# A change to a kernel

A Trainium2 kernel in raw Bass. Each change is traced through the code before it is run; then its result is given, and at the end why.

## The inputs

From the reference program:

~~~python
kernel_name = 'mk_decoder_postln_d2_seqx_r8_f0df78'
~~~

The reference program's inputs, by name, type and shape:

~~~text
x: float32 [8, 128, 512]
ctx_4096: float32 [8, 128, 512]
L0_attn_W_in: float32 [2048, 512]
L0_attn_conv_w: float32 [1024, 4]
L0_attn_conv_b: float32 [1024]
L0_attn_W_x: float32 [64, 1024]
L0_attn_W_dt: float32 [1024, 32]
L0_attn_b_dt: float32 [1024]
L0_attn_A_log: float32 [1024, 16]
L0_attn_D: float32 [1024]
L0_attn_W_out: float32 [512, 1024]
L0_ffn_qweight: int32 [512, 512]
L0_ffn_scales: float32 [512, 8]
L0_ffn_zeros: float32 [512, 8]
L0_ffn_lora_A: float32 [16, 512]
L0_ffn_lora_B: float32 [512, 16]
L0_ffn_bias: float32 [512]
L1_attn_Win: float32 [64, 512]
L1_attn_bin: float32 [64]
L1_attn_ln1_w: float32 [4, 64]
L1_attn_ln1_b: float32 [4, 64]
L1_attn_phz_re: float32 [4, 64]
L1_attn_phz_im: float32 [4, 64]
L1_attn_lc_re: float32 [4, 64]
L1_attn_lc_im: float32 [4, 64]
L1_attn_sc_lin: float32 [4, 64]
L1_attn_ln2_w: float32 [4, 64]
L1_attn_ln2_b: float32 [4, 64]
L1_attn_W1: float32 [4, 256, 64]
L1_attn_b1: float32 [4, 256]
L1_attn_W2: float32 [4, 64, 256]
L1_attn_b2: float32 [4, 64]
L1_attn_lnl_w: float32 [64]
L1_attn_lnl_b: float32 [64]
L1_attn_Wout: float32 [512, 64]
L1_attn_bout: float32 [512]
L1_xattn_Wq: float32 [512, 4096]
L1_xattn_bq: float32 [4096]
L1_xattn_Wkv: float32 [512, 2048]
L1_xattn_bkv: float32 [2048]
L1_xattn_Wo: float32 [4096, 512]
L1_xattn_bo: float32 [512]
L1_ffn_route_w: float32 [8, 512]
L1_ffn_A: float32 [8, 16, 512]
L1_ffn_Bw: float32 [8, 512, 16]
~~~

## The kernel

This version passes the check below. Parts that the changes do not touch are left out, as marked.

~~~python
from contextlib import ExitStack
import numpy as np
import concourse.bass as bass
from concourse import mybir
F32 = mybir.dt.float32
F32R = mybir.dt.float32r
I32 = mybir.dt.int32
U32 = mybir.dt.uint32
ALU = mybir.AluOpType
ACT = mybir.ActivationFunctionType
AX = mybir.AxisListType
P = 128
B = 8
L = 128
D = 512
KD = D // P
HB = B // 2
HT = HB * L
DI = 1024
MD = DI // P
NS = 16
NG = 2
GS = NS // NG
MP = MD // 2
RK = 32
SSM = RK + 2 * NS
CV = 4
DEPTH, DIM, DFF = 4, 64, 256
GP = 4
NR = 2 * MP * NS
OUT_AT = 86
ROUTED_FROM = 40
UNITS = []
# ... lines 34 to 37 left out
WORD = []
# ... lines 39 to 41 left out
FIRST = [min(n for n, u in enumerate(UNITS) if u[0] == i) for i in WORD]
LAST = [max(n for n, u in enumerate(UNITS) if u[0] == i) for i in WORD]
WSLOT = {i: p for p, i in enumerate(WORD)}
UNIT_OF = {u: n for n, u in enumerate(UNITS)}
BACK = 25
KVL = 8
KV_EMPTY = (1 + 1 * KVL + 5, 1 + 2 * KVL + 5)
NKV, GQ = 8, 4
TOPK = int(2 * np.log(L))
BIG = 3.0e38
SQ = float(1.0 / np.sqrt(128.0))
_COLS = [("convw", MD * CV), ("convb", MD), ("bdt", MD), ("alog", MD * NS), ("dskip", MD),
# ... lines 54 to 57 left out
COL = {}
# ... lines 59 to 62 left out
NPAR = _at
_ROWS = [("fbias", D), ("bout", D), ("bo", D), ("bin", DIM), ("b2", DEPTH * DIM), ("scl", DEPTH * DIM)]
ROW = {}
# ... lines 66 to 69 left out
NROW = _at
FOUR = ["q", "k_swap", "c_re", "c_im", "w_re", "w_im", "v_re", "v_im", "o_rr", "o_ii", "o_ri", "o_ir"]
# ... lines 72 to 106 left out
def decoder_kernel(nc, xT, xtok, ctxT, ctxtok, par, rows, four, win, wx, wdt, wout, qw, sc, ze,
                   loraA, loraBT, dwin, dw1, dw2, dwout, wq, wk, wv, wo, ra, bwT, out):
    scratch = nc.dram_tensor("bc_scratch", [2, NS, HT], F32, kind="Internal").ap()
    with ExitStack() as ctx:
        def sb(name, shape, dt=F32):
            return ctx.enter_context(nc.sbuf_tensor(name, shape, dt))
        names = {}
        def sem(name):
            names[name] = ctx.enter_context(nc.semaphore(name))
            return names[name]
        KB = 256
        with nc.sbuf_tensor("arena", [P, 172 * KB], F32) as arena, \
                nc.sbuf_tensor("x_tok", [P, B, D], F32) as x_tok, nc.sbuf_tensor("row", [P, NROW], F32) as row:
            pass
        with nc.sbuf_tensor("gap0", [P, 64 * KB], F32), nc.sbuf_tensor("x_split", [P, 16 * KB], F32R) as x_split, \
                nc.sbuf_tensor("gap1", [P, 16 * KB], F32), nc.sbuf_tensor("o_split", [P, 12 * KB], F32R) as o_split, \
                nc.sbuf_tensor("gap2", [P, 20 * KB], F32), nc.sbuf_tensor("w_split", [P, 44 * KB], F32R) as w_split:
            pass
        with nc.sbuf_tensor("gap3", [P, 48 * KB], F32), nc.sbuf_tensor("win_split", [P, 16 * KB], F32R) as win_split, \
                nc.sbuf_tensor("gap4", [P, 100 * KB], F32), nc.sbuf_tensor("in_split", [P, 32 * KB], F32R) as in_split:
            pass
        with nc.sbuf_tensor("gap5", [P, 56 * KB], F32), nc.sbuf_tensor("qw_sb", [P, 1, D], I32) as qw_sb:
            pass
        sb("arena_space", [P, 172 * KB + B * D + NROW])
        def part(at, size, parts=P):
            return arena[0:parts, int(at * KB):int(at * KB) + size]
# ... lines 133 to 138 left out
        halfneg = sb("halfneg", [P, 16])
        def pc(name):
            a, b = COL[name]
            return prm[:, a:b]
        def rw(name):
            a, b = ROW[name]
            return row[:, a:b]
        ident = pc("ident")
        psum = ctx.enter_context(nc.psum_tensor("psum", [P, 8 * 512], F32))
        bank = [psum[:, i * 512:(i + 1) * 512] for i in range(8)]
# ... lines 149 to 173 left out
        sp_w = part(128, GP * HT).rearrange("p (m t) -> p m t", m=GP)
        sp_r = part(136, GP * HT).rearrange("p (m t) -> p m t", m=GP)
        dtu = part(144, 4 * HT).rearrange("p (s n) -> p s n", s=4)
        wdt_sb = part(152, DI, RK)
        dt = part(156, MD * HT).rearrange("p (m t) -> p m t", m=MD)
        wout_sb = part(64, MD * D).rearrange("p (k n) -> p k n", k=MD)
        ssmT = sb("ssmT", [SSM, 2, HT])
# ... lines 181 to 224 left out
        KT = part(0, NKV * B * L).rearrange("p (g n) -> p g n", g=NKV)
        V = part(32, B * NKV * P).rearrange("p (b n) -> p b n", b=B)
# ... lines 227 to 247 left out
        ls = {n: sem(n) for n in (
# ... lines 249 to 255 left out
            "inproj", "in_evac", "conv_done", "u_done", "xp_done", "ssm_sq", "ssm_ve", "ssm_rs", "ssm_norm",
            "ssmT_done", "ssmT_sb", "dt_proj", "dt_abs", "dt_exp", "dt_relu", "dt_w0", "dt_w", "dt_base", "dt_ln", "skip_done",
            "dt_done", "dtu_done", "dA_done", "bu_done", "scan_done", "h_turned", "h_act", "h_dve", "skip_used", "ysum", "y_done",
            "wout_done",
# ... lines 260 to 266 left out
            "kv_ps", "kv_sb", "q_ps", "q_sb", "s_ps", "p_es", "p_exp", "p_norm", "t_ps", "t_sb",
            "av_ps", "o_sb", "op_ps",
            "r_ps", "r_wh", "wh_ps", "whT_done", "rf_ps",
        )}
        S = type("S", (), ls)
        block = ctx.enter_context(nc.Block())
        def lnc(stage, b):
            if stage == 4 and b >= HB:
                return stage * B + HB + b + 1
            if stage == 5 and b < HB:
                return stage * B - HB + b + 1
            return stage * B + b + 1
        def by_dve(k, c):
            return c == 1 and k % 8 == 3
        def weighed(k, c):
            if by_dve(k, c):
                return S.h_dve, k // 8 + 1
            return S.h_act, 2 * k - (k + 4) // 8 + c + 1
        def routed_at(s):
            at = s - ROUTED_FROM
            if 0 <= at < 4 * HB:
                return [(at // 4, at % 4, 2)]
            at = s - (2 * NKV * HB + 1)
            return [(HB + at - k, k, ((at % 2), 2, 3, 4 + at - k)[k]) for k in (3, 2, 1, 0) if 0 <= at - k < HB]
        SLOTS = 2 * NKV * HB + 8
        @block.sync
        def _(sp):
            def load(dst, src, s):
                sp.dma_start(dst, src).then_inc(s, 16)
# ... lines 296 to 303 left out
            for p in range(2, 16):
# ... lines 305 to 307 left out
                if p == 5:
                    load(wx_sb, wx, S.wx_in)
                    load(wdt_sb, wdt, S.wx_in)
            for h in range(2):
                sp.wait_ge(S.ssmT_sb, h + 1)
                sp.dma_start(scratch[h], ssmT[RK:RK + NS, h, :]).then_inc(S.bc_out, 16)
                sp.wait_ge(S.bc_out, 16 * (h + 1))
                if h == 0:
# ... lines 316 to 322 left out
                if h == 0:
                    sp.wait_ge(S.inproj, len(UNITS))
                    load(x_tok[:, :, :], xtok, S.xtok_in)
            sp.wait_ge(S.skip_used, MD)
# ... lines 327 to 356 left out
            NT = 2 * NKV * GQ
            AHEAD = 6
# ... lines 359 to 378 left out
        def _(pe):
            mm = nc.tensor.matmul
            def mm3(o, l, r, start, stop):
                mm(o, l[0], r[0], start=start, stop=False)
                mm(o, l[0], r[1], start=False, stop=False)
                return mm(o, l[1], r[0], start=False, stop=stop)
            def in_proj(n):
                i, h = UNITS[n]
                pe.wait_ge(S.wi_lo, WSLOT[i] + 1)
                if n >= 3:
                    pe.wait_ge(S.in_evac, n - 2)
                for k in range(KD):
                    if n == 0:
                        pe.wait_ge(S.xs_lo, k + 1)
                    if n == 1:
                        pe.wait_ge(S.xs_lo1, k + 1)
                    last = mm3(bank[n % 3][:, :], [win_s[:, e, WSLOT[i] % 4, k * P:(k + 1) * P] for e in range(2)],
                               [xin[:, e, h, k, :] for e in range(2)], start=(k == 0), stop=(k == KD - 1))
                last.then_inc(S.inproj, 1)
            def ssm_proj(h):
                pe.wait_ge(S.u_done, 2 * MD - 1 + h)
                pe.wait_ge(S.wx_in, 32)
                for b in range(HB):
                    for k in range(MD):
                        last = mm(bank[3 + h][:, b * SSM:(b + 1) * SSM], u[:, h * MD + k, b * L:(b + 1) * L],
                                  wx_sb[:, k, :], start=(k == 0), stop=(k == MD - 1))
                last.then_inc(S.xp_done, 1)
            def ssm_turn(h):
                pe.wait_ge(S.ssm_norm, h + 1)
                if h:
                    pe.wait_ge(S.ssmT_sb, 1)
                for b in range(HB):
                    last = nc.tensor.transpose(bank[5][0:SSM, b * L:(b + 1) * L], ssmn[:, h, b, :], ident)
                last.then_inc(S.ssmT_done, 1)
            def dt_proj(M):
                h, m = M // MD, M % MD
                if M % MD in (0, GP):
                    pe.wait_ge(S.ssmT_sb, (1 if M == 0 else 2))
                if M >= GP:
                    pe.wait_ge(S.dt_relu, M)
                elif M >= 2:
                    pe.wait_ge(S.dt_relu, M - 1)
                mm(bank[6 + M % 2 if M < GP else 5][:, :], wdt_sb[:, m * P:(m + 1) * P], ssmT[0:RK, h, :],
                   start=True, stop=True).then_inc(S.dt_proj, 1)
            for n in range(BACK):
                in_proj(n)
            ssm_proj(0)
            in_proj(BACK)
            in_proj(BACK + 1)
            ssm_turn(0)
            for i in range(2):
                in_proj(BACK + 2 + i)
                dt_proj(2 * i)
                dt_proj(2 * i + 1)
            ssm_proj(1)
            in_proj(BACK + 4)
            in_proj(BACK + 5)
            ssm_turn(1)
            in_proj(BACK + 6)
            pe.wait_ge(S.dt_relu, GP)
            def turn_state(k, e):
                pe.wait_ge(S.scan_done, 2 * k + e + 1)
                for c in range(2):
                    if k and e == 0:
                        pe.wait_ge(*weighed(k - 1, c))
                    for b in range(2 * c, 2 * c + 2):
                        last = nc.tensor.transpose(hT[:, c, b % 2, e, :], hst[:, (2 * k + e) % 4, b * L:(b + 1) * L],
                                                   ident)
                    if e or c:
                        last.then_inc(S.h_turned, 1)
            def sum_state(k):
                n, i = k % NS, k // NS * 2
                if n == 0 and i >= 2:
                    pe.wait_ge(S.y_done, i)
                for b in range(HB):
                    if b % 2 == 0:
                        pe.wait_ge(*weighed(k, b // 2))
                    for e in range(2):
                        last = mm(bank[6 + e][:, b * L:(b + 1) * L], hTs[:, k % 2, b, e, :], ident,
                                  start=(n == 0 and b == 0), stop=(n == NS - 1 and b == HB - 1), is_transpose=True)
                last.then_inc(S.ysum, 1)
                if n in (4, 6):
                    e = (n - 4) // 2
                    pe.wait_ge(S.skip_done, i + e + 1)
                    mm(bank[6 + e][:, :], skip[:, e, :], u[:, i + e, :],
                       start=False, stop=False).then_inc(S.skip_used, 1)
            def out_proj(b, ks, bk):
                for k in ks:
                    last = mm(bank[bk][:, :], g[:, b // HB * MD + k, (b % HB) * L:(b % HB + 1) * L], wout_sb[:, k, :],
                              start=(k == 0), stop=(k == MD - 1))
                if k == MD - 1:
                    last.then_inc(S.wout_done, 1)
            for k in range(NR):
                turn_state(k, 0)
                turn_state(k, 1)
                if k:
                    sum_state(k - 1)
                w, r = k // (2 * NS), k % (2 * NS)
                if w < 3 and r in (1, 5, 9, 13):
                    dt_proj(GP * (w + 1) + r // 4)
                if k >= OUT_AT and (k - OUT_AT) % 10 < MD:
                    b, at = (k - OUT_AT) // 10, (k - OUT_AT) % 10
                    if k == OUT_AT:
                        pe.wait_ge(S.y_done, MD)
                        pe.wait_ge(S.wout_in, 16 * MD)
                        pe.wait_ge(S.dt_relu, 2 * MD)
                    if b and at == 0:
                        pe.wait_ge(S.x_sum, lnc(0, b - 1))
                    if b < HB:
                        out_proj(b, (at,), 5)
            sum_state(NR - 1)
            pe.wait_ge(S.y_done, 2 * MD)
            def spectra(b):
                if b == 0:
                    pe.wait_ge(S.ctxtok_in, 16)
                    pe.wait_ge(S.four_in, 16)
                if b >= 1:
                    pe.wait_ge(S.m12_done, b)
                mm(bank[1][:, :], fm["q"], ctx_sb[:, b, :], start=True, stop=True)
                mm(bank[2][:, :], fm["k_swap"], ctx_sb[:, b, :], start=True, stop=True).then_inc(S.kf_done, 1)
                pe.wait_ge(S.x_done, lnc(0, b))
                mm(bank[0][:, :], fm["q"], x_tok[:, b, :], start=True, stop=True).then_inc(S.qf_done, 1)
            def correlate(b):
                pe.wait_ge(S.m12_done, b + 1)
                if b >= 1:
                    pe.wait_ge(S.ee_done, b)
                for t in range(KD):
                    o = bank[3][:, t * P:(t + 1) * P]
                    mm(o, m12[:, 0, t * P:(t + 1) * P], fm["c_re"], start=True, stop=False)
                    last = mm(o, m12[:, 1, t * P:(t + 1) * P], fm["c_im"], start=False, stop=True)
                last.then_inc(S.corr, 1)
            def weights(b):
                if b >= 1:
                    pe.wait_ge(S.m4_done, b)
                else:
                    pe.wait_ge(S.x_sum, lnc(0, B - 1))
                mm(bank[5][:, :], fm["v_re"], ctx_sb[:, b, :], start=True, stop=True)
# ... lines 516 to 524 left out
            def aggregate(b):
                pe.wait_ge(S.m4_done, b + 1)
                if b >= 1:
                    pe.wait_ge(S.x_sum, lnc(1, b - 1))
                for i, k in enumerate(("o_rr", "o_ri", "o_ir", "o_ii")):
                    last = mm(bank[7][:, :], fm[k], m4[:, i, :], start=(i == 0), stop=(i == 3))
                last.then_inc(S.xat_done, 1)
# ... lines 532 to 554 left out
            def turn(stage, b, n, bk):
                pe.wait_ge(S.x_done, lnc(stage, b))
                if n >= 2:
                    pe.wait_ge(S.xT_sb, n - 1)
                for k in range(KD):
                    last = nc.tensor.transpose(bank[bk][:, k * P:(k + 1) * P], x_tok[:, b, k * P:(k + 1) * P], ident)
                last.then_inc(S.xTt, 1)
# ... lines 562 to 651 left out
            def network_out(b):
                if b % HB == 0:
                    pe.wait_ge(S.d_yT, 2 * DEPTH + b // HB + 1)
                if b >= 2:
                    pe.wait_ge(S.x_sum, lnc(3, b - 2))
                mm(bank[2 + 4 * (b % 2)][:, :], dys[0:DIM, b // HB, (b % HB) * L:(b % HB + 1) * L], dwout_sb,
                   start=True, stop=True).then_inc(S.d_out, 1)
# ... lines 659 to 661 left out
            NU = 2 * NKV
            def turn_half(h, b, bk):
                gb = h * HB + b
                pe.wait_ge(S.x_done, lnc(3, gb))
                if b >= 2:
                    pe.wait_ge(S.x4_lo, gb - 1)
                for k in range(KD):
                    last = nc.tensor.transpose(bank[bk][:, k * P:(k + 1) * P], x_tok[:, gb, k * P:(k + 1) * P], ident)
                last.then_inc(S.xTt, 1)
# ... lines 671 to 770 left out
        def _(act):
            def av(o, i, f, **k):
                return nc.scalar.activation(o, i, f, **k)
            chain = [0]
            def link(ins):
                chain[0] += 1
                ins.then_inc(S.act_chain, 1)
                act.wait_ge(S.act_chain, chain[0])
            act.wait_ge(S.par_in, 16)
            av(amat[:, :], pc("alog"), ACT.Exp).then_inc(S.amat_done, 1)
            def split_in(p):
                act.wait_ge((S.w_in0, S.w_in1, S.w_in2, S.w_in3)[p % 4], 16 * (p // 4 + 1))
                if p >= 4:
                    act.wait_ge(S.inproj, LAST[p - 4] + 1)
                av(win_s[:, 0, p % 4, :], wring[:, p % 4, :], ACT.Identity).then_inc(S.wi_hi, 1)
            def silu_u(c):
                act.wait_ge(S.conv_done, c + 1)
                av(u[:, c % 2 * MD + c // 2, :], conv[:, c % 2, :], ACT.Silu).then_inc(S.u_done, 1)
            def in_out(n):
                for p in range(4, 16):
                    if FIRST[p] - 3 == n:
                        split_in(p)
                i, h = UNITS[n]
                act.wait_ge(S.inproj, n + 1)
                if i < MD:
                    c = 2 * i + h
                    if c >= 3:
                        act.wait_ge(S.conv_done, c - 2)
                    av(xpad[:, c % 3, :, CV - 1:], bank[n % 3][:, :].rearrange("p (b t) -> p b t", b=HB),
                       ACT.Identity).then_inc(S.in_evac, 1)
                    if c >= 1:
                        silu_u(c - 1)
                else:
                    av(g[:, h * MD + i - MD, :], bank[n % 3][:, :], ACT.Silu).then_inc(S.in_evac, 1)
            for h in range(2):
# ... lines 806 to 810 left out
                split_in(2 * h + 1)
            for n in range(BACK - 1):
                in_out(n)
            silu_u(2 * MD - 1)
            in_out(BACK - 1)
            def square(h):
                act.wait_ge(S.xp_done, h + 1)
                av(ssmsq[:, h, :], bank[3 + h][:, 0:HB * SSM], ACT.Square).then_inc(S.ssm_sq, 1)
            def turned_ssm(h):
                act.wait_ge(S.ssmT_done, h + 1)
                av(ssmT[:, h, :], bank[5][0:SSM, :], ACT.Identity).then_inc(S.ssmT_sb, 1)
            def abs_dt(M):
                act.wait_ge(S.dt_proj, M + 1)
                av(dt[:, M % MD, :], bank[6 + M % 2 if M < GP else 5][:, :], ACT.Abs,
                   bias=pc("bdt")[:, M % MD:M % MD + 1]).then_inc(S.dt_abs, 1)
            def exp_dt(M):
                act.wait_ge(S.dt_abs, M + 1)
                av(dt[:, M % MD, :], dt[:, M % MD, :], ACT.Exp, scale=-1.0).then_inc(S.dt_exp, 1)
            def ln_dt(M):
                act.wait_ge(S.dt_w, M + 1)
                av(sp_w[:, M % GP, :], sp_w[:, M % GP, :], ACT.Ln).then_inc(S.dt_ln, 1)
            square(0)
            in_out(BACK)
            in_out(BACK + 1)
            turned_ssm(0)
            for i in range(2):
                in_out(BACK + 2 + i)
                abs_dt(2 * i)
                abs_dt(2 * i + 1)
            for M in range(GP):
                exp_dt(M)
            square(1)
            for M in range(GP):
                ln_dt(M)
            in_out(BACK + 4)
            in_out(BACK + 5)
            turned_ssm(1)
            in_out(BACK + 6)
            act.wait_ge(S.zero_done, 1)
            act.wait_ge(S.in_evac, len(UNITS))
            av(psum[:, 0:3 * HT].rearrange("p (s t) -> p s t", t=L)[:, :, 0:1], zeros[:, :].unsqueeze(2), ACT.Identity)
            def decay(i):
                k, e = i // 2, i % 2
                M, n = k // NS * 2 + e, k % NS
                if n == 0:
                    act.wait_ge(S.dt_done, M + 1)
                if i >= 3:
                    act.wait_ge(S.scan_done, i - 2)
                c = M % MD * NS + n
                av(dA[:, i % 3, :].rearrange("p (b t) -> p b t", b=HB)[:, :, 1:],
                   dt[:, M % MD, :].rearrange("p (b t) -> p b t", b=HB)[:, :, 1:],
                   ACT.Exp, scale=amat[:, c:c + 1]).then_inc(S.dA_done, 1)
            def skip_of(M):
                if M >= 2:
                    act.wait_ge(S.skip_used, M - 1)
                av(skip[:, M % 2, :], ident, ACT.Identity,
                   scale=pc("dskip")[:, M % MD:M % MD + 1]).then_inc(S.skip_done, 1)
            def weigh(k):
                for c in range(2):
                    if by_dve(k, c):
                        continue
                    act.wait_ge(S.h_turned, 3 * k + 2 + c)
                    if k >= 2 and c == 0:
                        act.wait_ge(S.ysum, k - 1)
                    for b in range(2 * c, 2 * c + 2):
                        at = RK + NS + k % NS
                        last = av(hTs[:, k % 2, b, :, :], hT[:, c, b % 2, :, :], ACT.Identity,
                                  scale=ssmn[:, k // (MP * NS), b, at:at + 1])
                    last.then_inc(S.h_act, 1)
            for M in range(2):
                skip_of(M)
            for i in range(2):
                decay(i)
            for k in range(NR):
                if k + 1 < NR:
                    decay(2 * k + 2)
                    decay(2 * k + 3)
                weigh(k)
                w, r = k // (2 * NS), k % (2 * NS)
                if w < 3:
                    M = GP * (w + 1)
                    if r in (2, 6, 10, 14):
                        abs_dt(M + r // 4)
                    if r in (3, 7, 11, 15):
                        exp_dt(M + r // 4)
                    if r == 18:
                        for i in range(GP):
                            ln_dt(M + i)
                if k % NS == 2 and k >= NS:
                    for e in range(2):
                        skip_of(k // NS * 2 + e)
            def spectra(b):
                act.wait_ge(S.qf_done, b + 1)
                if b >= 1:
                    act.wait_ge(S.m12_done, b)
                av(qf, bank[0][:, :], ACT.Identity).then_inc(S.qf_sb, 1)
            def weights(b):
                act.wait_ge(S.rep_done, b + 1)
                for t in range(KD):
                    last = av(ee[:, t * P:(t + 1) * P], bank[3][:, t * P:(t + 1) * P], ACT.Exp, bias=negmax[:, t:t + 1])
                last.then_inc(S.ee_done, 1)
            def products(b):
                act.wait_ge(S.vf_done, b + 1)
                if b >= 1:
                    act.wait_ge(S.m4_done, b)
                av(vri[:, 0, :], bank[5][:, :], ACT.Identity)
                av(vri[:, 1, :], bank[6][:, :], ACT.Identity).then_inc(S.vri_sb, 1)
                act.wait_ge(S.wT_done, b + 1)
                av(wT, bank[4][:, :], ACT.Identity).then_inc(S.wT_sb, 1)
# ... lines 920 to 929 left out
            def turned(b, n, bk):
                act.wait_ge(S.xTt, n + 1)
                av(x2T[:, :, b * L:(b + 1) * L], bank[bk][:, :].rearrange("p (k t) -> p k t", k=KD),
                   ACT.Identity).then_inc(S.xT_sb, 1)
# ... lines 934 to 937 left out
            def keys_values(at):
                if at in KV_EMPTY:
                    return
                n = at - sum(at > e for e in KV_EMPTY)
                act.wait_ge(S.kv_ps, n + 1)
                o = bank[3 + 4 * (n % 2)][:, :]
                if n < 2 * NKV:
                    av(KT[:, n // 2, (n % 2) * HT:(n % 2 + 1) * HT], o, ACT.Identity,
                       bias=pc("bk")[:, n // 2:n // 2 + 1]).then_inc(S.kv_sb, 1)
                else:
                    b, c = (n - 2 * NKV) // 2, n % 2
                    av(V[:, b, c * 512:(c + 1) * 512], o, ACT.Identity).then_inc(S.kv_sb, 1)
            def split_q(n):
                if n < 2 * NKV * GQ:
                    act.wait_ge((S.wq_in0, S.wq_in1)[n % 2], 16 * (n // 2 + 1))
                    if n >= 3:
                        act.wait_ge(S.q_ps, n - 2)
                    av(wqs[:, 0, n % 3, :], wq_sb[:, n % 2, :], ACT.Identity).then_inc(S.wq_hi, 1)
            keys_values(0)
            for l in range(DEPTH + 1):
# ... lines 958 to 962 left out
                if l < DEPTH:
                    for h in range(2):
                        act.wait_ge(S.d_tr, 4 * l + h + 1)
                        av(dys[:, h, :], bank[4 * h][:, :], ACT.Silu, scale=pc("ln1w")[:, l:l + 1],
                           bias=pc("ln1b")[:, l:l + 1]).then_inc(S.d_ys, 1)
                        keys_values(1 + KVL * l + h)
                    for h in range(2):
# ... lines 970 to 972 left out
                for h in range(2):
                    act.wait_ge(S.d_tr, 4 * l + (2 if l < DEPTH else 0) + h + 1)
                    av(dys[0:DIM, h, :], bank[4 * h][0:DIM, :], ACT.Identity, scale=wn_, bias=bn_).then_inc(S.d_yT, 1)
                    if l < DEPTH:
                        keys_values(1 + KVL * l + 4 + h)
# ... lines 978 to 986 left out
            NU = 2 * NKV
            def split_o(n):
                act.wait_ge((S.wo_in0, S.wo_in1, S.wo_in2)[n % 3], 16 * (n // 3 + 1))
                if n >= 8:
                    act.wait_ge(S.op_ps, (n // GQ - 1) * HB)
                av(wos[:, 0, n % 8, :], wo_sb[:, n % 3, :], ACT.Identity).then_inc(S.wo_hi, 1)
            def turned_half(h, b, bk):
                gb = h * HB + b
                act.wait_ge(S.xTt, 2 * B + gb + 1)
                if h and b == 0:
                    act.wait_ge(S.q_ps, NKV * GQ)
                av(xs[:, 0, :, b * L:(b + 1) * L], bank[bk][:, :].rearrange("p (k t) -> p k t", k=KD),
                   ACT.Identity).then_inc(S.x4_hi, 1)
            for b in range(HB):
                turned_half(0, b, b % 2)
            def query_out(v, j):
                if v >= NU:
                    return
                act.wait_ge(S.q_ps, v * GQ + j + 1)
                av(qT[:, v % 2, j, :], bank[0][:, :], ACT.Identity,
                   bias=pc("bq")[:, (v % NKV) * GQ + j:(v % NKV) * GQ + j + 1]).then_inc(S.q_sb, 1)
            def routed(b, step, bk):
                if step == 0:
                    act.wait_ge(S.xTt, 3 * B + b + 1)
                    if b >= 2:
                        act.wait_ge(S.r_ps, b - 1)
                    av(x5T[:, b % 2, :, :], bank[bk][:, :].rearrange("p (k t) -> p k t", k=KD),
                       ACT.Identity).then_inc(S.xT_sb, 1)
                else:
                    act.wait_ge(S.wh_ps, b + 1)
                    if b >= 1:
                        act.wait_ge(S.rf_ps, b)
                    av(whT, bank[bk][:, 0:P], ACT.Identity).then_inc(S.whT_done, 1)
# ... lines 1020 to 1022 left out
            for s in range(SLOTS):
                v, b = s // HB, s % HB
                if s < NU * HB:
                    act.wait_ge(S.p_es, s + 1)
                    av(pe_[:, s % 2, :], pe_[:, s % 2, :], ACT.Exp, scale=SQ).then_inc(S.p_exp, 1)
                    if s == (NKV - 1) * HB:
                        for i in range(HB):
# ... lines 1030 to 1039 left out
                if 2 <= s < NU * HB + 2:
# ... lines 1041 to 1045 left out
                    av(osp[:, 0, r % 3, :], bank[3][:, :], ACT.Identity,
                       bias=pc("bv")[:, rv % NKV:rv % NKV + 1]).then_inc(S.o_hi, 1)
                for rb, step, bk in routed_at(s):
                    if step in (0, 2):
                        routed(rb, step, bk)
        def rstd(pool, stage, b):
            pool.wait_ge(S.ln_ve, lnc(stage, b))
            nc.gpsimd.tensor_tensor(lnrs[:, b:b + 1], lnve[:, b:b + 1], halfneg[:, 0:1], ALU.pow).then_inc(S.ln_rs, 1)
        @block.gpsimd
        def _(pool):
            gp = nc.gpsimd
            chain = [0]
            def link(ins):
                chain[0] += 1
                ins.then_inc(S.pool_chain, 1)
                pool.wait_ge(S.pool_chain, chain[0])
            link(gp.memset(halfneg[:, :], -0.5))
            gp.memset(xpad[:, :, :, 0:CV - 1], 0.0).then_inc(S.pad_zero, 1)
            def rest_of(out_, whole, hi, ready, value, done):
                pool.wait_ge(ready, value)
                gp.tensor_tensor(out_, whole, hi.bitcast(F32), ALU.subtract).then_inc(done, 1)
            def rest_in(p):
                rest_of(win_s[:, 1, p % 4, :], wring[:, p % 4, :], win_s[:, 0, p % 4, :], S.wi_hi, p + 1, S.wi_lo)
            def ssm_rstd(h):
                pool.wait_ge(S.ssm_ve, h + 1)
                gp.tensor_tensor(ssm_rs[:, h, 0:3 * HB], ssm_ms[:, h, 0:3 * HB], halfneg[:, 0:3 * HB],
                                 ALU.pow).then_inc(S.ssm_rs, 1)
            def base(M):
                pool.wait_ge(S.dt_relu, M + 1)
                pool.wait_ge(S.dt_w, M + 1)
                gp.tensor_tensor(sp_r[:, M % GP, :], sp_r[:, M % GP, :], dt[:, M % MD, :],
                                 ALU.subtract).then_inc(S.dt_base, 1)
            def step_size(M):
                pool.wait_ge(S.dt_ln, M + 1)
                pool.wait_ge(S.dt_base, M + 1)
                gp.tensor_tensor(dt[:, M % MD, :], sp_r[:, M % GP, :], sp_w[:, M % GP, :], ALU.add).then_inc(S.dt_done, 1)
            def step_in(M):
                if M >= 4:
                    pool.wait_ge(S.bu_done, (M // 2 - 2) * 2 * GS + 2 * (GS - 1) + M % 2 + 1)
                pool.wait_ge(S.dt_done, M + 1)
                gp.tensor_tensor(dtu[:, M % 4, :], dt[:, M % MD, :], u[:, M, :], ALU.mult).then_inc(S.dtu_done, 1)
            rest_in(0)
            rest_in(1)
            for k in range(KD):
                rest_of(xin[:, 1, 1, k, :], xTh[:, 1, k, :], xin[:, 0, 1, k, :], S.xs_hi, KD + k + 1, S.xs_lo1)
            for p in range(2, 14):
                rest_in(p)
            ssm_rstd(0)
            rest_in(14)
            rest_in(15)
            for M in range(GP):
                base(M)
            for M in range(2):
                step_size(M)
                step_in(M)
            ssm_rstd(1)
            pool.wait_ge(S.ssm_norm, 2)
            pool.wait_ge(S.wi_lo, len(WORD))
            for i in range(2 * MD * GS):
                j, q, e = i // (2 * GS), i // 2 % GS, i % 2
                k = j * NS + q * NG
                w, r = k // (2 * NS), k % (2 * NS)
                if e == 0 and w < 3 and r in (10, 14, 18, 22):
                    base(GP * (w + 1) + (r - 10) // 4)
                if e == 0 and k in (2, 4):
                    step_size(k // 2 + 1)
                if e == 0 and w < 3 and r in (24, 26, 28, 30):
                    step_size(GP * (w + 1) + (r - 24) // 2)
                if e == 0 and j + 1 < 2 * MP and q in (5, 6):
                    step_in(2 * (j + 1) + q - 5)
                if e == 0 and k >= OUT_AT + 14 and (k - OUT_AT - 14) % 10 == 0:
                    rstd(pool, 0, (k - OUT_AT - 14) // 10)
# ... lines 1118 to 1139 left out
            def table_start():
                pool.wait_ge(S.tab_e, 1)
                pool.wait_ge(S.wout_done, 2 * HB)
                gp.memset(ctab[:, :, 0:1], 1.0)
                gp.memset(stab[:, :, 0:1], 0.0)
                gp.tensor_copy(ctab[:, :, 1:2], ta.unsqueeze(2))
                link(gp.tensor_copy(stab[:, :, 1:2], tb.unsqueeze(2)))
            def table_round(k):
                sh = [P, DEPTH, k]
                cl, sl = ctab[:, :, 1:k + 1], stab[:, :, 1:k + 1]
                ck, sk = ctab[:, :, k:k + 1].to_broadcast(sh), stab[:, :, k:k + 1].to_broadcast(sh)
                cn, sn = ctab[:, :, k + 1:2 * k + 1], stab[:, :, k + 1:2 * k + 1]
                t0, t1 = ttmp[:, 0, :, 0:k], ttmp[:, 1, :, 0:k]
                gp.tensor_tensor(cn, cl, ck, ALU.mult)
                gp.tensor_tensor(t0, sl, sk, ALU.mult)
                gp.tensor_tensor(sn, sl, ck, ALU.mult)
                link(gp.tensor_tensor(t1, cl, sk, ALU.mult))
                gp.tensor_tensor(cn, cn, t0, ALU.subtract)
                link(gp.tensor_tensor(sn, sn, t1, ALU.add))
            def table_end():
                link(gp.memset(rtab.rearrange("p l (b t) -> p (l b) t", b=HB)[:, :, 0:1], 0.0))
                gp.tensor_tensor(dsc, rw("scl").rearrange("p (l o) -> p l o", l=DEPTH),
                                 pc("twoI").unsqueeze(1).to_broadcast([P, DEPTH, DIM]), ALU.mult).then_inc(S.tab_done, 1)
            table_start()
            rounds = [1 << r for r in range(7)]
# ... lines 1165 to 1168 left out
            link(gp.tensor_copy(ctab[DIM:P, :, :], stab[DIM:P, :, :]))
            def bias(b, n, name):
                pool.wait_ge(S.xTt, n + 1)
                gp.tensor_tensor(x_tok[:, b, :], x_tok[:, b, :], rw(name), ALU.add).then_inc(S.xbias, 1)
# ... lines 1173 to 1184 left out
            def rest_q(n):
                if n < 2 * NKV * GQ:
                    rest_of(wqs[:, 1, n % 3, :], wq_sb[:, n % 2, :], wqs[:, 0, n % 3, :], S.wq_hi, n + 1, S.wq_lo)
# ... lines 1188 to 1212 left out
        def _(dve):
            v = nc.vector
            chain = [0]
            def link(ins):
                chain[0] += 1
                ins.then_inc(S.dve_chain, 1)
                dve.wait_ge(S.dve_chain, chain[0])
            def tables():
                pr, pi = pc("pre"), pc("pim")
                T = [tsm[:, i, :] for i in range(12)]
# ... lines 1223 to 1259 left out
            def ln_a(stage, b, ps, ready, value):
                dve.wait_ge(ready, value)
                if stage == 0:
                    dve.wait_ge(S.xtok_in, 16)
                bias_n = {2: b + 1, 3: B + b + 1, 4: 2 * B + b + 1}.get(stage)
                if bias_n:
                    dve.wait_ge(S.xbias, bias_n)
                v.tensor_tensor(x_tok[:, b, :], x_tok[:, b, :], ps, ALU.add).then_inc(S.x_sum, 1)
                dve.wait_ge(S.x_sum, lnc(stage, b))
                link(v.bn_stats(lnst[:, b, :], x_tok[:, b, :]))
                link(v.bn_aggr(lnmv[:, b, :], lnst[:, b, :]))
                v.tensor_scalar(lnve[:, b:b + 1], lnmv[:, b, 1:2], 1e-5, None, ALU.add).then_inc(S.ln_ve, 1)
            def ln_b(stage, b):
                dve.wait_ge(S.ln_rs, lnc(stage, b))
                v.tensor_scalar(x_tok[:, b, :], x_tok[:, b, :], lnmv[:, b, 0:1], lnrs[:, b:b + 1],
                                ALU.subtract, ALU.mult).then_inc(S.x_done, 1)
            v.memset(zeros[:, :], 0.0).then_inc(S.zero_done, 1)
            dve.wait_ge(S.par_in, 16)
            dve.wait_ge(S.amat_done, 1)
            link(v.tensor_scalar(amat[:, :], amat[:, :], -1.0, None, ALU.mult))
            for k in range(KD):
                dve.wait_ge(S.xs_hi, k + 1)
# ... lines 1282 to 1284 left out
            for c in range(2 * MD):
# ... lines 1286 to 1289 left out
                acc = conv[:, c % 2, :].rearrange("p (b t) -> p b t", b=HB)
                w = pc("convw")[:, m * CV:(m + 1) * CV]
                link(v.tensor_scalar(acc, xpad[:, c % 3, :, 0:L], w[:, 0:1], pc("convb")[:, m:m + 1],
                                     ALU.mult, ALU.add))
                for j in range(1, CV):
                    ins = v.scalar_tensor_tensor(out=acc, in0=xpad[:, c % 3, :, j:j + L], scalar=w[:, j:j + 1],
                                                 in1=acc, op0=ALU.mult, op1=ALU.add)
                    if j < CV - 1:
                        link(ins)
                    else:
                        ins.then_inc(S.conv_done, 1)
            def ssm_stats(h):
                dve.wait_ge(S.ssm_sq, h + 1)
                link(v.tensor_reduce(ssm_ss[:, h, 0:4 * HB], ssmsq[:, h, :].rearrange("p (a c) -> p a c", c=NS), AX.X,
                                     ALU.add))
                ss = ssm_ss[:, h, 0:4 * HB].rearrange("p (b c) -> p b c", b=HB)
                ms = ssm_ms[:, h, 0:3 * HB].rearrange("p (b c) -> p b c", b=HB)
                link(v.tensor_tensor(ms[:, :, 0:1], ss[:, :, 0:1], ss[:, :, 1:2], ALU.add))
                link(v.tensor_scalar(ms[:, :, 0:1], ms[:, :, 0:1], 1.0 / RK, 1e-6, ALU.mult, ALU.add))
                v.tensor_scalar(ms[:, :, 1:3], ss[:, :, 2:4], 1.0 / NS, 1e-6, ALU.mult, ALU.add).then_inc(S.ssm_ve, 1)
            def ssm_normed(h):
                rs = ssm_rs[:, h, 0:3 * HB].rearrange("p (b c) -> p b c", b=HB)
                dve.wait_ge(S.ssm_rs, h + 1)
                pb = bank[3 + h][:, 0:HB * SSM].rearrange("p (b c) -> p b c", b=HB)
                for i, (a, b_) in enumerate(((0, RK), (RK, RK + NS), (RK + NS, SSM))):
                    ins = v.tensor_tensor(ssmn[:, h, :, a:b_], pb[:, :, a:b_],
                                          rs[:, :, i:i + 1].to_broadcast([P, HB, b_ - a]), ALU.mult)
                    if i < 2:
                        link(ins)
                    else:
                        ins.then_inc(S.ssm_norm, 1)
            def relu_dt(M):
                dve.wait_ge(S.dt_abs, M + 1)
                v.tensor_scalar(sp_r[:, M % GP, :], bank[6 + M % 2 if M < GP else 5][:, :],
                                pc("bdt")[:, M % MD:M % MD + 1], 0.0, ALU.add, ALU.max).then_inc(S.dt_relu, 1)
            def one_plus(M):
                dve.wait_ge(S.dt_exp, M + 1)
                v.tensor_scalar(sp_w[:, M % GP, :], dt[:, M % MD, :], 1.0, None, ALU.add).then_inc(S.dt_w0, 1)
                dve.wait_ge(S.dt_w0, M + 1)
                v.scalar_tensor_tensor(out=dt[:, M % MD, :], in0=sp_w[:, M % GP, :], scalar=1.0, in1=dt[:, M % MD, :],
                                       op0=ALU.subtract, op1=ALU.subtract).then_inc(S.dt_w, 1)
            def weigh(k):
                dve.wait_ge(S.h_turned, 3 * k + 3)
                dve.wait_ge(S.ysum, k - 1)
                at = RK + NS + k % NS
                for b in range(2, HB):
                    last = v.tensor_scalar(hTs[:, k % 2, b, :, :], hT[:, 1, b % 2, :, :],
                                           ssmn[:, k // (MP * NS), b, at:at + 1], None, ALU.mult)
                last.then_inc(S.h_dve, 1)
            def scan(i):
                k, e = i // 2, i % 2
                dve.wait_ge(S.dA_done, i + 1)
                dve.wait_ge(S.bu_done, k // NG * 2 + e + 1)
                if k >= 2:
                    dve.wait_ge(S.h_turned, 3 * (k - 2) + (3 if e else 1))
                v.tensor_tensor_scan(hst[:, i % 4, :], dA[:, i % 3, :], bu[:, (k // NG * 2 + e) % 4, k % NG, :], 0.0,
                                     ALU.mult, ALU.add).then_inc(S.scan_done, 1)
            def finish_y(M):
                dve.wait_ge(S.ysum, (M // 2 + 1) * NS)
                v.tensor_tensor(g[:, M, :], bank[6 + M % 2][:, :], g[:, M, :], ALU.mult).then_inc(S.y_done, 1)
            ssm_stats(0)
            ssm_normed(0)
            for M in range(GP):
                relu_dt(M)
            for M in range(GP):
                one_plus(M)
            ssm_stats(1)
            ssm_normed(1)
            for k in range(NR):
                j, n = k // NS, k % NS
                w, r = k // (2 * NS), k % (2 * NS)
                scan(2 * k)
                if k and by_dve(k - 1, 1):
                    weigh(k - 1)
                if n == 1 and j >= 1:
                    finish_y(2 * j - 2)
                    finish_y(2 * j - 1)
                scan(2 * k + 1)
                if w < 3:
                    M = GP * (w + 1)
                    if r in (4, 8, 12, 16):
                        relu_dt(M + r // 4 - 1)
                    if r in (5, 9, 13, 17):
                        one_plus(M + (r - 5) // 4)
                if k >= OUT_AT + 9 and (k - OUT_AT - 9) % 10 == 0:
                    ln_a(0, (k - OUT_AT - 9) // 10, bank[5][:, :], S.wout_done, (k - OUT_AT - 9) // 10 + 1)
                if k >= OUT_AT + 17 and (k - OUT_AT - 17) % 10 == 0:
                    ln_b(0, (k - OUT_AT - 17) // 10)
            for M in range(2 * MD - 2, 2 * MD):
                finish_y(M)
            ln_b(0, HB - 1)
            link(v.memset(m9, -BIG))
            def spectra(b):
                dve.wait_ge(S.qf_sb, b + 1)
                dve.wait_ge(S.kf_done, b + 1)
                if b >= 1:
                    dve.wait_ge(S.corr, b)
                v.tensor_tensor(m12, qf.unsqueeze(1).to_broadcast([P, 2, D]),
                                psum[:, D:3 * D].rearrange("p (i n) -> p i n", i=2), ALU.mult).then_inc(S.m12_done, 1)
            def topk(b):
                dve.wait_ge(S.corr, b + 1)
                cor = bank[3][:, :]
                for t in range(KD):
                    o = slice(t * P, (t + 1) * P)
                    last = v.max(mx8[:, t * 8:t * 8 + 8], cor[:, o])
                link(last)
                v.tensor_scalar(negmax.unsqueeze(2), mx8.rearrange("p (t n) -> p t n", t=KD)[:, :, 0:1], -1.0, None,
                                ALU.mult)
                for t in range(KD):
# ... lines 1399 to 1402 left out
                for t in range(KD):
                    last = v.max(nx8[:, t * 8:t * 8 + 8], rep1[:, t * P:(t + 1) * P])
                link(last)
                link(v.tensor_copy(m9.rearrange("p (t n) -> p t n", t=KD)[:, :, 0:TOPK - 8],
# ... lines 1407 to 1420 left out
            def products(b):
                dve.wait_ge(S.wf_done, b + 1)
                dve.wait_ge(S.vri_sb, b + 1)
                if b >= 1:
                    dve.wait_ge(S.xat_done, b)
                v.tensor_tensor(m4[:, 0:2, :], vri, bank[5][:, :].unsqueeze(1).to_broadcast([P, 2, D]), ALU.mult)
                v.tensor_tensor(m4[:, 2:4, :], vri, bank[6][:, :].unsqueeze(1).to_broadcast([P, 2, D]),
                                ALU.mult).then_inc(S.m4_done, 1)
# ... lines 1429 to 1466 left out
            def stats(h):
                for b in range(h * HB, (h + 1) * HB):
                    last = v.bn_stats(dst[:, b, :], dh[:, b, :])
                link(last)
                for b in range(h * HB, (h + 1) * HB):
                    last = v.bn_aggr(dmv[:, b, :], dst[:, b, :])
                link(last)
                hs = slice(h * HB, (h + 1) * HB)
                v.tensor_scalar(dve_[:, hs], dmv[:, hs, 1:2].rearrange("p b o -> p (b o)"), 1e-5, None,
                                ALU.add).then_inc(S.d_ve, 1)
                link(v.tensor_tensor(dhc[:, hs, :], dh[:, hs, :], dmv[:, hs, 0:1].to_broadcast([P, HB, DIM]),
                                     ALU.subtract))
            def norm(n, h, copies, free):
                dve.wait_ge(S.d_rs, n)
                if free:
                    dve.wait_ge(S.d_tr, free)
                hs = slice(h * HB, (h + 1) * HB)
                for c in range(copies):
                    last = v.tensor_tensor(dyn[:, h, :, c * DIM:(c + 1) * DIM], dhc[:, hs, :],
                                           drs[:, hs].unsqueeze(2).to_broadcast([P, HB, DIM]), ALU.mult)
                last.then_inc(S.d_yn, 1)
# ... lines 1488 to 1526 left out
            def network_ln(h):
                for b in range(h * HB, (h + 1) * HB):
                    ln_a(3, b, bank[2 + 4 * (b % 2)][:, :], S.d_out, b + 1)
                    if b % HB:
                        ln_b(3, b - 1)
                ln_b(3, (h + 1) * HB - 1)
            network_ln(0)
            NU = 2 * NKV
            sh = [P, GQ, P]
            def soft_a(s):
                dve.wait_ge(S.s_ps, s + 1)
                ps = bank[1][:, :].rearrange("p (j m) -> p j m", j=GQ)
                link(v.tensor_reduce(amax[:, :], ps, AX.X, ALU.max))
                if s >= 2:
                    dve.wait_ge(S.p_norm, s - 1)
                v.tensor_tensor(pe_[:, s % 2, :].rearrange("p (j m) -> p j m", j=GQ), ps,
                                amax[:, :].unsqueeze(2).to_broadcast(sh), ALU.subtract).then_inc(S.p_es, 1)
            def soft_b(s):
                dve.wait_ge(S.p_exp, s + 1)
                pr = pe_[:, s % 2, :].rearrange("p (j m) -> p j m", j=GQ)
                link(v.tensor_reduce(asum[:, 0, :], pr, AX.X, ALU.add))
                link(v.reciprocal(ainv[:, :], asum[:, 0, :]))
                if s >= 1:
                    dve.wait_ge(S.t_ps, s)
                v.tensor_tensor(pn.rearrange("p (j m) -> p j m", j=GQ), pr, ainv[:, :].unsqueeze(2).to_broadcast(sh),
                                ALU.mult).then_inc(S.p_norm, 1)
            def x_rest(h, b, bk):
                dve.wait_ge(S.x4_hi, h * HB + b + 1)
                o = slice(b * L, (b + 1) * L)
                v.tensor_tensor(xs[:, 1, :, o], bank[bk][:, :].rearrange("p (k t) -> p k t", k=KD),
                                xs[:, 0, :, o].bitcast(F32), ALU.subtract).then_inc(S.x4_lo, 1)
            def o_rest(r):
                dve.wait_ge(S.o_hi, r + 1)
                u = r // HB % NKV
                v.scalar_tensor_tensor(out=osp[:, 1, r % 3, :], in0=bank[3][:, :], scalar=pc("bv")[:, u:u + 1],
                                       in1=osp[:, 0, r % 3, :].bitcast(F32), op0=ALU.add,
                                       op1=ALU.subtract).then_inc(S.o_sb, 1)
            def route(b):
                dve.wait_ge(S.r_ps, b + 1)
                link(v.tensor_copy(logits, bank[2][:, P:P + 8]))
                link(v.max(rt8, logits))
                link(v.max_index(ri8[:, :], rt8, logits))
                link(v.tensor_copy(rif, ri8[:, :]))
                link(v.tensor_scalar(rwt, pc("iota8"), rif[:, 0:1], rt8[:, 0:1], ALU.is_equal, ALU.mult))
                if b >= 1:
                    dve.wait_ge(S.wh_ps, b)
                v.tensor_tensor(wh.rearrange("p (e r) -> p e r", e=8), bank[2][:, 0:P].rearrange("p (e r) -> p e r", e=8),
                                rwt.unsqueeze(2).to_broadcast([P, 8, 16]), ALU.mult).then_inc(S.r_wh, 1)
# ... lines 1575 to 1599 left out
def kernel(**inp):
# ... lines 1601 to 1604 left out
    def cols(v):
        return v.reshape(-1, P).T
    def twice(v):
        return cat([v.T, v.T], 0)
# ... lines 1609 to 1611 left out
    vals = {
# ... lines 1613 to 1624 left out
        "iota8": np.tile(np.arange(8, dtype=np.float32), (P, 1)),
# ... lines 1626 to 1630 left out
    def groups(s):
        return s.T.reshape(KD, 2, D).transpose(1, 0, 2)
# ... lines 1633 to 1654 left out
    args = [nc.dram_tensor(n, v.shape, mybir.dt.from_np(v.dtype), kind="ExternalInput").ap() for n, v in arrays.items()]
    args.append(nc.dram_tensor("out", (B, L, D), F32, kind="ExternalOutput").ap())
# ... lines 1657 to 1660 left out
~~~

## The check

Each version is built for the chip and then run in the instruction-level simulator with its race detector on. The run must end, and the outputs must be finite and agree with the reference within bounds. A version can fail by a data race, a semaphore race, a deadlock, NaN or inf, wrong values, a read of memory that it has not written, or a refusal by the build. The simulator fills memory that was never written with NaN and refuses most reads of bytes that still belong to an earlier tile.

## Change 1, to the kernel above

~~~diff
--- before.py
+++ after.py
@@ -276,6 +276,8 @@
             if stage == 5 and b < HB:
                 return stage * B - HB + b + 1
             return stage * B + b + 1
+        def dt_bank(M):
+            return bank[(6, 7, 5, 3)[M] if M < GP else 5]
         def by_dve(k, c):
             return c == 1 and k % 8 == 3
         def weighed(k, c):
@@ -415,10 +417,8 @@
                 if M % MD in (0, GP):
                     pe.wait_ge(S.ssmT_sb, (1 if M == 0 else 2))
                 if M >= GP:
-                    pe.wait_ge(S.dt_relu, M)
-                elif M >= 2:
-                    pe.wait_ge(S.dt_relu, M - 1)
-                mm(bank[6 + M % 2 if M < GP else 5][:, :], wdt_sb[:, m * P:(m + 1) * P], ssmT[0:RK, h, :],
+                    pe.wait_ge(S.dt_w, M)
+                mm(dt_bank(M)[:, :], wdt_sb[:, m * P:(m + 1) * P], ssmT[0:RK, h, :],
                    start=True, stop=True).then_inc(S.dt_proj, 1)
             for n in range(BACK):
                 in_proj(n)
@@ -431,11 +431,9 @@
                 dt_proj(2 * i)
                 dt_proj(2 * i + 1)
             ssm_proj(1)
-            in_proj(BACK + 4)
-            in_proj(BACK + 5)
-            ssm_turn(1)
-            in_proj(BACK + 6)
-            pe.wait_ge(S.dt_relu, GP)
+            for n in range(BACK + 4, len(UNITS)):
+                in_proj(n)
+            pe.wait_ge(S.dt_w, GP)
             def turn_state(k, e):
                 pe.wait_ge(S.scan_done, 2 * k + e + 1)
                 for c in range(2):
@@ -474,6 +472,9 @@
                 if k:
                     sum_state(k - 1)
                 w, r = k // (2 * NS), k % (2 * NS)
+                if k == 22:
+                    pe.wait_ge(S.dt_w, 2 * GP)
+                    ssm_turn(1)
                 if w < 3 and r in (1, 5, 9, 13):
                     dt_proj(GP * (w + 1) + r // 4)
                 if k >= OUT_AT and (k - OUT_AT) % 10 < MD:
@@ -821,11 +822,12 @@
                 av(ssmT[:, h, :], bank[5][0:SSM, :], ACT.Identity).then_inc(S.ssmT_sb, 1)
             def abs_dt(M):
                 act.wait_ge(S.dt_proj, M + 1)
-                av(dt[:, M % MD, :], bank[6 + M % 2 if M < GP else 5][:, :], ACT.Abs,
-                   bias=pc("bdt")[:, M % MD:M % MD + 1]).then_inc(S.dt_abs, 1)
+                bias = pc("bdt")[:, M % MD:M % MD + 1]
+                av(sp_r[:, M % GP, :], dt_bank(M)[:, :], ACT.Relu, bias=bias).then_inc(S.dt_relu, 1)
+                av(dt[:, M % MD, :], dt_bank(M)[:, :], ACT.Abs, bias=bias).then_inc(S.dt_abs, 1)
             def exp_dt(M):
                 act.wait_ge(S.dt_abs, M + 1)
-                av(dt[:, M % MD, :], dt[:, M % MD, :], ACT.Exp, scale=-1.0).then_inc(S.dt_exp, 1)
+                av(dt_bank(M)[:, :], dt[:, M % MD, :], ACT.Exp, scale=-1.0).then_inc(S.dt_exp, 1)
             def ln_dt(M):
                 act.wait_ge(S.dt_w, M + 1)
                 av(sp_w[:, M % GP, :], sp_w[:, M % GP, :], ACT.Ln).then_inc(S.dt_ln, 1)
@@ -842,10 +844,8 @@
             square(1)
             for M in range(GP):
                 ln_dt(M)
-            in_out(BACK + 4)
-            in_out(BACK + 5)
-            turned_ssm(1)
-            in_out(BACK + 6)
+            for n in range(BACK + 4, len(UNITS)):
+                in_out(n)
             act.wait_ge(S.zero_done, 1)
             act.wait_ge(S.in_evac, len(UNITS))
             av(psum[:, 0:3 * HT].rearrange("p (s t) -> p s t", t=L)[:, :, 0:1], zeros[:, :].unsqueeze(2), ACT.Identity)
@@ -889,6 +889,8 @@
                 w, r = k // (2 * NS), k % (2 * NS)
                 if w < 3:
                     M = GP * (w + 1)
+                    if k == 23:
+                        turned_ssm(1)
                     if r in (2, 6, 10, 14):
                         abs_dt(M + r // 4)
                     if r in (3, 7, 11, 15):
@@ -1095,10 +1097,11 @@
             rest_in(15)
             for M in range(GP):
                 base(M)
-            for M in range(2):
-                step_size(M)
-                step_in(M)
+            step_size(0)
+            step_in(0)
             ssm_rstd(1)
+            step_size(1)
+            step_in(1)
             pool.wait_ge(S.ssm_norm, 2)
             pool.wait_ge(S.wi_lo, len(WORD))
             for i in range(2 * MD * GS):
@@ -1318,15 +1321,11 @@
                         link(ins)
                     else:
                         ins.then_inc(S.ssm_norm, 1)
-            def relu_dt(M):
-                dve.wait_ge(S.dt_abs, M + 1)
-                v.tensor_scalar(sp_r[:, M % GP, :], bank[6 + M % 2 if M < GP else 5][:, :],
-                                pc("bdt")[:, M % MD:M % MD + 1], 0.0, ALU.add, ALU.max).then_inc(S.dt_relu, 1)
             def one_plus(M):
                 dve.wait_ge(S.dt_exp, M + 1)
-                v.tensor_scalar(sp_w[:, M % GP, :], dt[:, M % MD, :], 1.0, None, ALU.add).then_inc(S.dt_w0, 1)
+                v.tensor_scalar(sp_w[:, M % GP, :], dt_bank(M)[:, :], 1.0, None, ALU.add).then_inc(S.dt_w0, 1)
                 dve.wait_ge(S.dt_w0, M + 1)
-                v.scalar_tensor_tensor(out=dt[:, M % MD, :], in0=sp_w[:, M % GP, :], scalar=1.0, in1=dt[:, M % MD, :],
+                v.scalar_tensor_tensor(out=dt[:, M % MD, :], in0=sp_w[:, M % GP, :], scalar=1.0, in1=dt_bank(M)[:, :],
                                        op0=ALU.subtract, op1=ALU.subtract).then_inc(S.dt_w, 1)
             def weigh(k):
                 dve.wait_ge(S.h_turned, 3 * k + 3)
@@ -1350,8 +1349,6 @@
             ssm_stats(0)
             ssm_normed(0)
             for M in range(GP):
-                relu_dt(M)
-            for M in range(GP):
                 one_plus(M)
             ssm_stats(1)
             ssm_normed(1)
@@ -1367,8 +1364,6 @@
                 scan(2 * k + 1)
                 if w < 3:
                     M = GP * (w + 1)
-                    if r in (4, 8, 12, 16):
-                        relu_dt(M + r // 4 - 1)
                     if r in (5, 9, 13, 17):
                         one_plus(M + (r - 5) // 4)
                 if k >= OUT_AT + 9 and (k - OUT_AT - 9) % 10 == 0:
~~~

### Trace

1. The diff, hunk by hunk.
 - `dt_bank(M)`: banks 6, 7, 5, 3 for M=0..3, bank 5 after that.
 - PE `dt_proj`: waits `dt_w >= M` for M>=4, with no such wait for M=2,3. Its `ssmT_sb` wait is kept.
 - PE prologue: `ssm_turn(1)` is removed, units 29..31 run in a row, then the wait is `dt_w >= 4`.
 - PE loop: at k=22, wait `dt_w >= 8`, then `ssm_turn(1)` into bank 5.
 - ACT `abs_dt`: adds Relu into `sp_r` (inc `dt_relu`). `exp_dt` writes PSUM instead of `dt`.
 - ACT prologue: `turned_ssm(1)` is removed. ACT loop: it is called at k=23.
 - Pool: `ssm_rstd(1)` moves before `step_size(1)`.
 - DVE: `relu_dt` is removed with its `dt_abs` waits. `one_plus` reads `dt_bank(M)`.

2. New banks in the prologue. Does `dt_proj(3)` overwrite bank 3 while `ssm_proj(0)` data is still read? PE ran `ssm_turn(0)` first, behind `ssm_norm >= 1`. DVE reaches that count by its last read of bank 3, and its stats came through `ssm_sq`, so ACT's square read is over. Bank 5 for M=2 was read by `turned_ssm(0)`, and `dt_proj(0)` waits `ssmT_sb >= 1`. Banks 6 and 7 take M=0,1 for the first time. All four banks are distinct, so dropping the M>=2 wait costs nothing.

3. Legality and values. ACT may write fp32 to PSUM, and the Exp output is fp32. `one_plus` has one PSUM tensor input per instruction: the first reads the bank only, the second reads `sp_w` from SBUF and the bank. The second still computes (w-1)-e into `dt`. Relu(x+bias) equals the removed add and max. `dt_relu` is now counted only on ACT, once per M.

4. Does ACT's Exp collide with another engine on the bank? It follows ACT's own reads and `dt_abs >= M+1`. DVE reads after `dt_exp >= M+1`. PE rewrites bank 5 for M=5 only after `dt_w >= 5`. For M=4 the wait is `dt_w >= 4`, which covers M=2's use of bank 5. The loop's entry wait `dt_w >= 4` frees banks 3, 6 and 7 before `turn_state` and `sum_state`.

5. `sp_r` reuse. ACT writes slot 0 for M=4 at its k=2. Slot 0 was last read by `step_size(0)`, and ACT's `decay(0)` waited `dt_done >= 1`. M=5 at k=6 uses slot 1, read by `step_size(1)` before the Pool loop. For M=6 at k=10, ACT has passed `weigh(10)`, so scan 20 ran behind `bu_done`, which Pool raises after `step_size(2)` at its k=2. M=7 at k=14 is likewise after `step_size(3)` at k=4. These close.

6. Pool's new order. `ssm_rstd(1)` waits `ssm_ve >= 2`, from DVE `ssm_stats(1)` after `one_plus(3)`. That needs `ssm_sq >= 2`, from ACT `square(1)` after `exp_dt(3)`, which needs `xp_done >= 2` from `ssm_proj(1)`. PE reaches this after `dt_proj(3)`. `one_plus` needs nothing from Pool, so no cycle forms here.

7. Units 29..31. PE needs `wi_lo` up to 16, and Pool runs `rest_in(15)` before `base(0)`. `in_evac` comes from ACT, which runs `in_out(29)` to `in_out(31)` after `ln_dt(3)`, and that needs only `dt_w >= 4`. The prologue drains. PE at `dt_w >= 4` passes.

8. Moved turn: who waits for `ssmT_sb >= 2`? The kept line in `dt_proj` is
 `if M % MD in (0, GP): pe.wait_ge(S.ssmT_sb, (1 if M == 0 else 2))`.
 With MD=8 and GP=4:
 - M=0: waits for 1.
 - M=4: 4 % 8 = 4 is in the tuple and M is not 0, so it waits for 2.
 - M=8 and M=12: wait for 2.
 M=4 reads only `ssmT[0:RK, 0, :]`, since h=0, yet the wait value is still 2.

9. Where is `dt_proj(4)` called? In the PE loop `if w < 3 and r in (1, 5, 9, 13): dt_proj(GP * (w + 1) + r // 4)`. At k=1, w=0 and r=1, so the argument is 4 + 0 = 4. PE therefore stops at k=1 on `ssmT_sb >= 2`.

10. Who brings `ssmT_sb` to 2? `turned_ssm(0)` gives the first increment. The second is `turned_ssm(1)`, which now sits only under `if k == 23` in ACT's loop and first waits `ssmT_done >= 2`. That count comes from `ssm_turn(1)`, which PE issues at k=22, behind the k=1 wait in PE's own program order. PE waits for something that only its later instruction can start.

11. Could another line supply the increment? The other printed uses of `ssmT_sb` are the sync engine's `wait_ge(S.ssmT_sb, h + 1)` and PE's waits, which only read it. The old placement ran `ssm_turn(1)` and `turned_ssm(1)` before either loop, so the value was 2 by k=1. The diff deletes both calls and leaves the value in `dt_proj` alone.

12. Spread of the stall. ACT at k=2 needs `h_turned` from PE's `turn_state(2, ...)`, which is behind the blocked wait. DVE scans then stop once they need `h_turned` for k>=2. Nothing reaches PE's k=22. The stall does not depend on timing.

13. Remaining places, briefly. At k=22, `dt_w >= 8` would cover bank 5 after M=7, and `dt_proj(8)` at k=33 would follow `ssmT_sb >= 2`. At k=86 bank 5 is covered only by `dt_relu >= 16`, but `turn_state(86, ...)` waits `scan_done >= 173`. DVE issues scan 172 after `one_plus(15)` at k=77, and the Trainium skill describes the Vector queue as strict FIFO. None of this is reached.

14. Weighing. Banks, `sp_r` reuse, operands and the Pool order hold. The fault is certain on every schedule: PE's wait for 2 at k=1 precedes the transpose at k=22 that would lead to it. No race or bad value was found before that point. The expected result is a deadlock.

Verdict before the run: it deadlocks (chance of passing: 3 in 100).

### Result

The version deadlocked.

~~~text
DeadlockException: Deadlock detected!
simulate(): machine quiescent with 7 timeline(s) still parked — deadlock:
  Core 0: ACT waits for PE, PE waits for ACT.
  Core 0: ACT is stuck at I-8218 (EventSemaphore, just before kernel.py:774): h_turned (Sem183) is 6 and must be >= 8. PE I-1009 (Matmult, kernel.py:443) would add 1, but comes 6 instructions after I-1001, where PE is stuck; 377 more instructions would add to it.
  Core 0: PE is stuck at I-1001 (EventSemaphore, just before kernel.py:421): ssmT_sb (Sem168) is 1 and must be >= 2. ACT I-8481 (Activation, kernel.py:774) would add 1, but comes 168 instructions after I-8218, where ACT is stuck.
  Core 0: DVE is stuck at I-12261 (EventSemaphore, just before kernel.py:1344): dA_done (Sem180) is 8 and must be >= 9. ACT I-8228 (Activation, kernel.py:774) would add 1, but comes 7 instructions after I-8218, where ACT is stuck; 247 more instructions would add to it.
  Core 0: SP is stuck at I-102 (DMACopy, kernel.py:315): ssmT_sb (Sem168) is 1 and must be >= 2. ACT I-8481 (Activation, kernel.py:774) would add 1, but comes 168 instructions after I-8218, where ACT is stuck.
  Core 0: PL is stuck at I-11113 (TensorTensor, kernel.py:1128): scan_done (Sem182) is 8 and must be >= 11. DVE I-12262 (TensorScalarPtr, kernel.py:1344) would add 1, but comes 1 instruction after I-12261, where DVE is stuck; 247 more instructions would add to it.
~~~

## Trying a fix

Steps 8 to 10 found this. PE I-1001 is that wait at k=1: ssmT_sb (Sem168) is 1, 2 wanted; ACT I-8481 is turned_ssm(1), behind ACT's stuck I-8218. The repair must ask only for the half that dt_proj reads, which is h + 1.

~~~diff
--- before.py
+++ after.py
@@ -416,5 +416,5 @@
                 h, m = M // MD, M % MD
                 if M % MD in (0, GP):
-                    pe.wait_ge(S.ssmT_sb, (1 if M == 0 else 2))
+                    pe.wait_ge(S.ssmT_sb, h + 1)
                 if M >= GP:
                     pe.wait_ge(S.dt_w, M)
~~~

M=4 now waits for 1, which turned_ssm(0) gave; M=8 and M=12 still wait for 2, given at ACT's k=23 before PE's k=33. The late increment follows PE's earlier waits. SP's second copy now runs only after k=23, and its left-out loads likely serve k=64 onward. Bank 5 at k=22 is guarded by dt_w. The hidden risk is a fault beyond k=1 in lines left out; it looks small. Chance of passing: 88 in 100.

The patched version passed the check.

The run confirms that the deadlock is gone; the patched version was not run on a chip. The patch cures the fault and gives up no part of the change. Its waits at M=4 and M=12 repeat those of M=0 and M=8 on PE's own queue, so they add no order. What SP's left-out loads serve was a guess, since those lines are not printed. At k=86 `dt_relu` no longer marks DVE's last read of bank 5; `scan_done >= 173` covers it.

## Why change 1 failed

The deciding rule comes from the code and the message: a wait never ends when an increment that it needs can come only after a later instruction of the same queue. Before the change both turns stood in the prologue, ahead of either loop, so a guard stricter than the half being read did no harm.

A chip would hang too: the Trainium skill's page "Debugging Trainium Hangs" names unsatisfiable semaphore waits as a cause.

The trace in hindsight. The forecast of a deadlock was right, and by the real cause: steps 8 to 11 decided it.

Step 12 is false in "DVE scans then stop once they need `h_turned`": DVE stopped in scan(8), k=4, at `dA_done >= 9`, which that scan tests first. ACT had issued decays 0 to 7, giving 8.

Step 13 is false in "`one_plus(15)` at k=77": r=17 with w=2 gives k=81 (k=77 is `one_plus(14)`). That is still before scan 172 at k=86, so its ordering stands.

To carry over. When a producer is moved later in a queue, list every wait on its semaphore, evaluate each wait's value for every iteration that meets it (here M=0 asked for 1 and passed, and M=4 asked for 2), and check that the increment does not depend on something behind that wait in the same queue. Look especially at kept guards stricter than the data their instruction reads.
